# A change to a kernel

A Trainium2 kernel in raw Bass. Each change is traced through the code before it is run; then its result is given, and at the end why.

## The inputs

The reference program's inputs, by name, type and shape:

~~~text
r_dense_features: float32 [512, 128]
ids: int32 [512, 26]
tbl_0: float32 [1250, 128]
tbl_1: float32 [125000, 128]
tbl_2: float32 [12500, 128]
tbl_3: float32 [1000, 128]
tbl_4: float32 [1250, 128]
tbl_5: float32 [1250, 128]
tbl_6: float32 [1250, 128]
tbl_7: float32 [1250, 128]
tbl_8: float32 [1000, 128]
tbl_9: float32 [12500, 128]
tbl_10: float32 [1250, 128]
tbl_11: float32 [1250, 128]
tbl_12: float32 [12500, 128]
tbl_13: float32 [1250, 128]
tbl_14: float32 [1000, 128]
tbl_15: float32 [12500, 128]
tbl_16: float32 [1000, 128]
tbl_17: float32 [1250, 128]
tbl_18: float32 [12500, 128]
tbl_19: float32 [1000, 128]
tbl_20: float32 [12500, 128]
tbl_21: float32 [12500, 128]
tbl_22: float32 [1000, 128]
tbl_23: float32 [1000, 128]
tbl_24: float32 [1000, 128]
tbl_25: float32 [1000, 128]
W_top1: float32 [607, 512]
b_top1: float32 [512]
W_top2: float32 [512, 256]
b_top2: float32 [256]
W_top3: float32 [256, 1]
~~~

## The kernel

This version passes the check below.

~~~python
import concourse.bass as bass
from concourse import mybir
from contextlib import ExitStack
B, D = 512, 128
NTBL = 26
F = NTBL + 1
P = 128
NT = B // P
HID1, HID2 = 512, 256
NPAIR = F * (F - 1) // 2
NDIFF = (F - 1) // 2
FW = F + NDIFF
FROWS = 9
KT = F // FROWS
PK = FROWS * NDIFF
QUAD = 32
NQ = P // QUAD
HALF = QUAD // 2
GRP = 4
GROUPS = [(a, min(GRP, NTBL - a)) for a in range(0, NTBL, GRP)]
NG = len(GROUPS)
def pair_rows():
    rows = []
    for f in range(F):
        for d in range(1, NDIFF + 1):
            g = (f + d) % F
            lo, hi = min(f, g), max(f, g)
            rows.append(lo * F - lo * (lo + 1) // 2 + hi - lo - 1)
    return rows
def dlrm_tower(nc, ids, dense, tables, w1pairs, w1dense, b1, w2, b2, w3, out):
    fp32 = mybir.dt.float32
    i32 = mybir.dt.int32
    ALU = mybir.AluOpType
    ACT = mybir.ActivationFunctionType
    ctx = ExitStack()
    with ctx:
        def sb(name, shape, dt=fp32):
            return ctx.enter_context(nc.sbuf_tensor(name, shape, dt))
        def bank(name):
            return ctx.enter_context(nc.psum_tensor(name, [P, 512], fp32))
        def sem(name):
            return ctx.enter_context(nc.semaphore(name))
        gram_dram = nc.dram_tensor("gram_dram", [NT, F, FW, P], fp32, kind="Internal").ap()
        ids_sb = sb("ids_sb", [P, NT, NTBL], i32)
        dense_sb = sb("dense_sb", [P, NT, D])
        rows = sb("rows", [P, NT, NTBL, D])
        XT = sb("XT", [P, NT, P * F + QUAD - F])
        denseT = sb("denseT", [P, NT, P])
        gram = sb("gram", [P, 2, FW, QUAD])
        Z = sb("Z", [PK, NT, KT, P])
        w1p = sb("w1p", [PK, KT, HID1])
        w1d = sb("w1d", [P, 2, HID1])
        w1s = sb("w1s", [P, HID1])
        w2_sb = sb("w2_sb", [P, HID1 // P, HID2])
        w3_sb = sb("w3_sb", [P, HID2 // P])
        b1_sb = sb("b1_sb", [P, HID1 // P])
        b2_sb = sb("b2_sb", [P, HID2 // P])
        h1 = sb("h1", [P, 2, HID1 // P, P])
        h2 = sb("h2", [P, 2, HID2 // P, P])
        y_sb = sb("y_sb", [1, B])
        ident = sb("ident", [P, P])
        tp_bank = [bank("tp0"), bank("tp1")]
        gram_bank = [bank("gram0"), bank("gram1")]
        h1_bank = [bank("h1a"), bank("h1b")]
        h2_bank = bank("h2b")
        ids_in = sem("ids_in")
        dense_in = sem("dense_in")
        w1_in = sem("w1_in")
        w_in = sem("w_in")
        rows_in = [[sem(f"rows_in{t}_{j}") for j in range(NG)] for t in range(NT)]
        id_zero = sem("id_zero")
        ident_ready = sem("ident_ready")
        pad_ready = sem("pad_ready")
        w1s_ready = sem("w1s_ready")
        transposed = sem("transposed")
        xt_dve = sem("xt_dve")
        xt_act = sem("xt_act")
        gram_done = sem("gram_done")
        gram_dve = sem("gram_dve")
        gram_act = sem("gram_act")
        gram_out = [sem(f"gram_out{t}") for t in range(NT)]
        z_in = [sem(f"z_in{t}") for t in range(NT)]
        h1_done = sem("h1_done")
        h1_act = sem("h1_act")
        h1_dve = sem("h1_dve")
        h2_done = sem("h2_done")
        h2_act = sem("h2_act")
        y_done = sem("y_done")
        y_dve = sem("y_dve")
        out_done = sem("out_done")
        def fill(t, j):
            return 1 + t * NG + j
        def dve_fills(n):
            return (n + 1) // 2
        def act_fills(n):
            return n // 2
        def xt_view(t):
            return XT[:, t, 0:P * F].rearrange("d (s f) -> d f s", f=F)
        block = ctx.enter_context(nc.Block())
        @block.sync
        def _(sp):
            sp.dma_start(ids_sb[:, :, :], ids.rearrange("(t p) f -> p t f", p=P)).then_inc(ids_in, 16)
            sp.dma_start(dense_sb[:, :, :], dense.rearrange("(t p) d -> p t d", p=P)).then_inc(dense_in, 16)
            sp.dma_start(w1d[:, :, :], w1dense.rearrange("(a p) n -> p a n", p=P)).then_inc(w1_in, 16)
            sp.dma_start(w1p[:, :, :], w1pairs.rearrange("(k p) n -> p k n", p=PK)).then_inc(w_in, 16)
            sp.dma_start(w2_sb[:, :, :], w2.rearrange("(c p) n -> p c n", p=P)).then_inc(w_in, 16)
            sp.dma_start(b1_sb[:, :], b1).then_inc(w_in, 16)
            sp.dma_start(b2_sb[:, :], b2).then_inc(w_in, 16)
            sp.dma_start(w3_sb[:, :], w3).then_inc(w_in, 16)
            for t in range(NT):
                sp.wait_ge(gram_dve, t + 1)
                sp.wait_ge(gram_act, t + 1)
                for q in range(NQ):
                    sp.dma_start(gram_dram[t, :, :, q * QUAD:(q + 1) * QUAD],
                                 gram[q * QUAD:q * QUAD + F, t % 2, :, :]).then_inc(gram_out[t], 16)
                sp.wait_ge(gram_out[t], 16 * NQ)
                for k in range(KT):
                    f0 = k * FROWS
                    src = bass.AP(gram_dram.tensor, ((t * F + f0) * FW + f0 + 1) * P,
                                  [[(FW + 1) * P, FROWS], [P, NDIFF], [1, P]])
                    sp.dma_start(Z[:, t, k, :], src).then_inc(z_in[t], 16)
            sp.wait_ge(y_dve, NT)
            sp.dma_start(out, y_sb[:, :]).then_inc(out_done, 16)
            sp.wait_ge(out_done, 16)
        @block.gpsimd
        def _(pool):
            nc.gpsimd.memset(ident[:, :], 0.0).then_inc(id_zero, 1)
            pool.wait_ge(id_zero, 1)
            nc.gpsimd.affine_select(out=ident[:, :], in_=ident[:, :], compare_op=ALU.not_equal, fill=1.0,
                                    base=0, pattern=[[-1, P]], channel_multiplier=1).then_inc(ident_ready, 1)
            pool.wait_ge(ids_in, 16)
            for t in range(NT):
                for j, (a, n) in enumerate(GROUPS):
                    for f in range(a, a + n):
                        pool.indirect_dma_start(
                            rows[:, t, f, :], None, tables[f],
                            bass.IndirectOffsetOnAxis(ap=ids_sb[:, t, f:f + 1], axis=0)).then_inc(rows_in[t][j], 16)
        @block.tensor
        def _(pe):
            def transposes(t, j):
                n = fill(t, j)
                a, cnt = GROUPS[j]
                pe.wait_ge(rows_in[t][j], 16 * cnt)
                if n % 2 == 0:
                    pe.wait_ge(xt_dve, dve_fills(n))
                elif n > 1:
                    pe.wait_ge(xt_act, act_fills(n))
                for c in range(cnt):
                    last = nc.tensor.transpose(tp_bank[n % 2][:, c * P:(c + 1) * P], rows[:, t, a + c, :], ident[:, :])
                last.then_inc(transposed, 1)
            def grams(t):
                n = fill(t, NG)
                pe.wait_ge(xt_dve, dve_fills(n))
                pe.wait_ge(xt_act, act_fills(n))
                for h in range(2):
                    if t >= 1:
                        pe.wait_ge(gram_dve if h == 0 else gram_act, t)
                    for s in range(HALF):
                        for q in range(NQ):
                            p = QUAD * q + HALF * h + s
                            last = nc.tensor.matmul(
                                gram_bank[h][QUAD * q:QUAD * (q + 1), s * F:(s + 1) * F],
                                XT[:, t, p * F:p * F + QUAD], XT[:, t, p * F:(p + 1) * F], start=True, stop=True)
                    last.then_inc(gram_done, 1)
            def mlp(t):
                pe.wait_ge(z_in[t], 16 * KT)
                for m in range(HID1 // P):
                    if m % 2 == 0 and t >= 1:
                        pe.wait_ge(h1_act if m == 0 else h1_dve, t)
                    ps = h1_bank[m // 2][:, (m % 2) * P:(m % 2 + 1) * P]
                    nc.tensor.matmul(ps, w1s[:, m * P:(m + 1) * P], denseT[:, t, :], start=True, stop=False)
                    for k in range(KT):
                        last = nc.tensor.matmul(ps, w1p[:, k, m * P:(m + 1) * P], Z[:, t, k, :],
                                                start=False, stop=(k == KT - 1))
                    if m % 2:
                        last.then_inc(h1_done, 1)
                pe.wait_ge(h1_act, t + 1)
                pe.wait_ge(h1_dve, t + 1)
                if t >= 1:
                    pe.wait_ge(y_dve, t)
                for m in range(HID2 // P):
                    for k in range(HID1 // P):
                        last = nc.tensor.matmul(h2_bank[:, m * P:(m + 1) * P], w2_sb[:, k, m * P:(m + 1) * P],
                                                h1[:, t % 2, k, :], start=(k == 0), stop=(k == HID1 // P - 1))
                last.then_inc(h2_done, 1)
                pe.wait_ge(h2_act, t + 1)
                for k in range(HID2 // P):
                    last = nc.tensor.matmul(h2_bank[0:1, HID2:HID2 + P], w3_sb[:, k:k + 1], h2[:, t % 2, k, :],
                                            start=(k == 0), stop=(k == HID2 // P - 1))
                last.then_inc(y_done, 1)
            pe.wait_ge(ident_ready, 1)
            pe.wait_ge(dense_in, 16)
            for t in range(NT):
                last = nc.tensor.transpose(tp_bank[0][:, t * P:(t + 1) * P], dense_sb[:, t, :], ident[:, :])
            last.then_inc(transposed, 1)
            pe.wait_ge(pad_ready, 1)
            pe.wait_ge(w1s_ready, 1)
            pe.wait_ge(w_in, 16 * 5)
            for t in range(NT):
                for j in range(NG):
                    transposes(t, j)
                    if j == 2 and t >= 1:
                        mlp(t - 1)
                grams(t)
            mlp(NT - 1)
        @block.vector
        def _(dve):
            def empty_fill(t, j):
                n = fill(t, j)
                a, cnt = GROUPS[j]
                dve.wait_ge(transposed, n + 1)
                nc.vector.tensor_copy(xt_view(t)[:, 1 + a:1 + a + cnt, :],
                                      tp_bank[0][:, 0:cnt * P].rearrange("d (f s) -> d f s", f=cnt)).then_inc(xt_dve, 1)
            nc.vector.memset(XT[:, :, P * F:], 0.0).then_inc(pad_ready, 1)
            dve.wait_ge(transposed, 1)
            nc.vector.tensor_copy(XT[:, :, 0:P * F].rearrange("d t (s f) -> d t s f", f=F)[:, :, :, 0],
                                  tp_bank[0][:, :].rearrange("d (t s) -> d t s", t=NT))
            nc.vector.tensor_copy(denseT[:, :, :], tp_bank[0][:, :].rearrange("d (t s) -> d t s", t=NT)).then_inc(xt_dve, 1)
            dve.wait_ge(w1_in, 16)
            nc.vector.tensor_add(w1s[:, :], w1d[:, 0, :], w1d[:, 1, :]).then_inc(w1s_ready, 1)
            def h1_relu(t):
                dve.wait_ge(h1_done, 2 * t + 2)
                for m in (2, 3):
                    last = nc.vector.tensor_scalar(h1[:, t % 2, m, :], h1_bank[1][:, (m - 2) * P:(m - 1) * P],
                                                   b1_sb[:, m:m + 1], 0.0, ALU.add, ALU.max)
                last.then_inc(h1_dve, 1)
            def y_copy(t):
                dve.wait_ge(y_done, t + 1)
                nc.vector.tensor_copy(y_sb[0:1, t * P:(t + 1) * P], h2_bank[0:1, HID2:HID2 + P]).then_inc(y_dve, 1)
            dve.wait_ge(w_in, 16 * 5)
            for t in range(NT):
                for j in range(NG):
                    if fill(t, j) % 2 == 0:
                        empty_fill(t, j)
                    if j == 2 and t >= 1:
                        h1_relu(t - 1)
                        y_copy(t - 1)
                dve.wait_ge(gram_done, 2 * t + 1)
                if t >= 2:
                    dve.wait_ge(gram_out[t - 2], 16 * NQ)
                g = gram_bank[0][:, 0:HALF * F].rearrange("p (s g) -> p g s", g=F)
                nc.vector.tensor_copy(gram[:, t % 2, 0:F, 0:HALF], g)
                nc.vector.tensor_copy(gram[:, t % 2, F:FW, 0:HALF], g[:, 0:NDIFF, :]).then_inc(gram_dve, 1)
            h1_relu(NT - 1)
            y_copy(NT - 1)
        @block.scalar
        def _(act):
            def empty_fill(t, j):
                n = fill(t, j)
                a, cnt = GROUPS[j]
                act.wait_ge(transposed, n + 1)
                nc.scalar.copy(xt_view(t)[:, 1 + a:1 + a + cnt, :],
                               tp_bank[1][:, 0:cnt * P].rearrange("d (f s) -> d f s", f=cnt)).then_inc(xt_act, 1)
            def relus(t):
                act.wait_ge(h1_done, 2 * t + 1)
                for m in (0, 1):
                    last = nc.scalar.activation(h1[:, t % 2, m, :], h1_bank[0][:, m * P:(m + 1) * P], ACT.Relu,
                                                bias=b1_sb[:, m:m + 1])
                last.then_inc(h1_act, 1)
                act.wait_ge(h2_done, t + 1)
                for m in range(HID2 // P):
                    last = nc.scalar.activation(h2[:, t % 2, m, :], h2_bank[:, m * P:(m + 1) * P], ACT.Relu,
                                                bias=b2_sb[:, m:m + 1])
                last.then_inc(h2_act, 1)
            act.wait_ge(w_in, 16 * 5)
            for t in range(NT):
                for j in range(NG):
                    if fill(t, j) % 2:
                        empty_fill(t, j)
                    if j == 2 and t >= 1:
                        relus(t - 1)
                act.wait_ge(gram_done, 2 * t + 2)
                if t >= 2:
                    act.wait_ge(gram_out[t - 2], 16 * NQ)
                g = gram_bank[1][:, 0:HALF * F].rearrange("p (s g) -> p g s", g=F)
                nc.scalar.copy(gram[:, t % 2, 0:F, HALF:], g)
                nc.scalar.copy(gram[:, t % 2, F:FW, HALF:], g[:, 0:NDIFF, :]).then_inc(gram_act, 1)
            relus(NT - 1)
def kernel(**inputs):
    import numpy as np
    import concourse.bacc as bacc
    from concourse import mybir as mb
    from concourse.bass_utils import run_bass_kernel_spmd
    nc = bacc.Bacc("TRN2", target_bir_lowering=False, num_devices=1)
    w1 = np.asarray(inputs["W_top1"])
    laid = {
        "ids": np.asarray(inputs["ids"]),
        "dense": np.asarray(inputs["r_dense_features"]),
        "w1pairs": w1[D:D + NPAIR][pair_rows()],
        "w1dense": np.concatenate([w1[0:D], w1[D + NPAIR:]], axis=0),
        "b1": np.asarray(inputs["b_top1"]).reshape(HID1 // P, P).T,
        "w2": np.asarray(inputs["W_top2"]),
        "b2": np.asarray(inputs["b_top2"]).reshape(HID2 // P, P).T,
        "w3": np.asarray(inputs["W_top3"]).reshape(HID2 // P, P).T,
    }
    for f in range(NTBL):
        laid[f"tbl_{f}"] = np.asarray(inputs[f"tbl_{f}"])
    arrays, aps = {}, {}
    for name, a in laid.items():
        a = np.ascontiguousarray(a)
        arrays[f"in_{name}"] = a
        aps[name] = nc.dram_tensor(f"in_{name}", a.shape, mb.dt.from_np(a.dtype), kind="ExternalInput").ap()
    out = nc.dram_tensor("out_0", (1, B), mb.dt.float32, kind="ExternalOutput").ap()
    dlrm_tower(nc, aps["ids"], aps["dense"], [aps[f"tbl_{f}"] for f in range(NTBL)], aps["w1pairs"],
               aps["w1dense"], aps["b1"], aps["w2"], aps["b2"], aps["w3"], out)
    r = run_bass_kernel_spmd(nc, [arrays], core_ids=[0])
    return r.results[0]["out_0"].reshape(B, 1)
~~~

## The check

Each version is built for the chip and then run in the instruction-level simulator with its race detector on. The run must end, and the outputs must be finite and agree with the reference within bounds. A version can fail by a data race, a semaphore race, a deadlock, NaN or inf, wrong values, a read of memory that it has not written, or a refusal by the build. The simulator fills memory that was never written with NaN and refuses most reads of bytes that still belong to an earlier tile.

## Change 1, to the kernel above

~~~diff
--- before.py
+++ after.py
@@ -2,11 +2,24 @@
 from concourse import mybir
 from contextlib import ExitStack
 B, D = 512, 128
-NTBL = 26
+ROWS = [1250, 125000, 12500, 1000, 1250, 1250, 1250, 1250, 1000, 12500, 1250, 1250, 12500, 1250, 1000, 12500,
+        1000, 1250, 12500, 1000, 12500, 12500, 1000, 1000, 1000, 1000]
+NTBL = len(ROWS)
 F = NTBL + 1
 P = 128
 NT = B // P
+HOT = [f for f in range(NTBL) if ROWS[f] == min(ROWS)]
+COLD = [f for f in range(NTBL) if f not in HOT]
+ORDER = HOT + COLD
+NH, NC = len(HOT), len(COLD)
+HROWS = min(ROWS)
+HJ = 8
+HP = HROWS // HJ
+ACT_J = [6, 7]
+DVE_J = [j for j in range(HJ) if j not in ACT_J]
+PE_J = [0, 1, 6, 2, 3, 7, 4, 5]
 HID1, HID2 = 512, 256
+M1, M2 = HID1 // P, HID2 // P
 NPAIR = F * (F - 1) // 2
 NDIFF = (F - 1) // 2
 FW = F + NDIFF
@@ -15,20 +28,27 @@
 PK = FROWS * NDIFF
 QUAD = 32
 NQ = P // QUAD
-HALF = QUAD // 2
+SPB = 8
+NB = QUAD // SPB
 GRP = 4
-GROUPS = [(a, min(GRP, NTBL - a)) for a in range(0, NTBL, GRP)]
+GROUPS = [(a, min(GRP, NC - a)) for a in range(0, NC, GRP)]
 NG = len(GROUPS)
+FILLS = [(t, j) for t in range(NT) for j in range(NG)]
+W_LOADS = 5
+def due(o):
+    return max(0, (7 * o) // 5)
 def pair_rows():
+    place = [0] + [1 + t for t in ORDER]
     rows = []
     for f in range(F):
         for d in range(1, NDIFF + 1):
-            g = (f + d) % F
-            lo, hi = min(f, g), max(f, g)
+            a, b = place[f], place[(f + d) % F]
+            lo, hi = min(a, b), max(a, b)
             rows.append(lo * F - lo * (lo + 1) // 2 + hi - lo - 1)
     return rows
 def dlrm_tower(nc, ids, dense, tables, w1pairs, w1dense, b1, w2, b2, w3, out):
     fp32 = mybir.dt.float32
+    fp32r = mybir.dt.float32r
     i32 = mybir.dt.int32
     ALU = mybir.AluOpType
     ACT = mybir.ActivationFunctionType
@@ -42,42 +62,70 @@
             return ctx.enter_context(nc.semaphore(name))
         gram_dram = nc.dram_tensor("gram_dram", [NT, F, FW, P], fp32, kind="Internal").ap()
         ids_sb = sb("ids_sb", [P, NT, NTBL], i32)
+        ids_f = sb("ids_f", [P, NT, NH])
+        idsT = sb("idsT", [NH, B], fp32r)
         dense_sb = sb("dense_sb", [P, NT, D])
-        rows = sb("rows", [P, NT, NTBL, D])
-        XT = sb("XT", [P, NT, P * F + QUAD - F])
+        rows = sb("rows", [P, NT, NC, D])
+        XT = sb("XT", [P, NT, P, QUAD])
         denseT = sb("denseT", [P, NT, P])
-        gram = sb("gram", [P, 2, FW, QUAD])
+        table = sb("table", [HP, 2, HJ, D])
+        high = sb("high", [HP, 2, HJ, D], fp32r)
+        low = sb("low", [HP, 2, HJ, D], fp32r)
+        onehot = sb("onehot", [HP, HJ, B], fp32r)
+        dist = sb("dist", [HP, 2, B])
+        row_id = sb("row_id", [HP, HJ])
+        row_id_i = sb("row_id_i", [HP, HJ], i32)
+        minus_row_id = sb("minus_row_id", [HP, HJ])
+        gram = sb("gram", [P, 2, 2, FW, QUAD])
         Z = sb("Z", [PK, NT, KT, P])
         w1p = sb("w1p", [PK, KT, HID1])
         w1d = sb("w1d", [P, 2, HID1])
         w1s = sb("w1s", [P, HID1])
-        w2_sb = sb("w2_sb", [P, HID1 // P, HID2])
-        w3_sb = sb("w3_sb", [P, HID2 // P])
-        b1_sb = sb("b1_sb", [P, HID1 // P])
-        b2_sb = sb("b2_sb", [P, HID2 // P])
-        h1 = sb("h1", [P, 2, HID1 // P, P])
-        h2 = sb("h2", [P, 2, HID2 // P, P])
+        w2_sb = sb("w2_sb", [P, M1, HID2])
+        w3_sb = sb("w3_sb", [P, M2])
+        b1_sb = sb("b1_sb", [P, M1])
+        b2_sb = sb("b2_sb", [P, M2])
+        h1 = sb("h1", [P, M1, P])
+        h2 = sb("h2", [P, M2, P])
         y_sb = sb("y_sb", [1, B])
         ident = sb("ident", [P, P])
+        ident_r = sb("ident_r", [NH, NH], fp32r)
         tp_bank = [bank("tp0"), bank("tp1")]
         gram_bank = [bank("gram0"), bank("gram1")]
         h1_bank = [bank("h1a"), bank("h1b")]
         h2_bank = bank("h2b")
+        look_bank = gram_bank
+        bcast_bank = h1_bank
+        idsT_bank = h2_bank
+        bcast_act_bank = bank("bcast_act")
         ids_in = sem("ids_in")
         dense_in = sem("dense_in")
+        table_in = [sem("table_in0"), sem("table_in1")]
         w1_in = sem("w1_in")
         w_in = sem("w_in")
         rows_in = [[sem(f"rows_in{t}_{j}") for j in range(NG)] for t in range(NT)]
         id_zero = sem("id_zero")
         ident_ready = sem("ident_ready")
+        iota_ready = sem("iota_ready")
+        row_id_ready = sem("row_id_ready")
+        ids_f_ready = sem("ids_f_ready")
+        idsT_ready = sem("idsT_ready")
+        idsT_used = sem("idsT_used")
         pad_ready = sem("pad_ready")
         w1s_ready = sem("w1s_ready")
+        high_ready = sem("high_ready")
+        low_ready = sem("low_ready")
+        bcast_ready = sem("bcast_ready")
+        bcast_act_ready = sem("bcast_act_ready")
+        dist_ready = sem("dist_ready")
+        hot_dve = sem("hot_dve")
+        hot_act = sem("hot_act")
+        hot_used = sem("hot_used")
+        look_out = sem("look_out")
         transposed = sem("transposed")
-        xt_dve = sem("xt_dve")
-        xt_act = sem("xt_act")
+        xt_in = sem("xt_in")
         gram_done = sem("gram_done")
-        gram_dve = sem("gram_dve")
-        gram_act = sem("gram_act")
+        gram_in = sem("gram_in")
         gram_out = [sem(f"gram_out{t}") for t in range(NT)]
         z_in = [sem(f"z_in{t}") for t in range(NT)]
         h1_done = sem("h1_done")
@@ -88,31 +136,34 @@
         y_done = sem("y_done")
         y_dve = sem("y_dve")
         out_done = sem("out_done")
-        def fill(t, j):
-            return 1 + t * NG + j
-        def dve_fills(n):
-            return (n + 1) // 2
-        def act_fills(n):
-            return n // 2
-        def xt_view(t):
-            return XT[:, t, 0:P * F].rearrange("d (s f) -> d f s", f=F)
+        def slots(t):
+            return XT[:, t, :, :].rearrange("d (r a) f -> d f a r", a=2)
         block = ctx.enter_context(nc.Block())
         @block.sync
         def _(sp):
+            def load_table(o):
+                if o >= 2:
+                    sp.wait_ge(low_ready, o - 1)
+                sp.dma_start(table[:, o % 2, :, :],
+                             tables[HOT[o]].rearrange("(p j) d -> p j d", j=HJ)).then_inc(table_in[o % 2], 16)
             sp.dma_start(ids_sb[:, :, :], ids.rearrange("(t p) f -> p t f", p=P)).then_inc(ids_in, 16)
+            load_table(0)
             sp.dma_start(dense_sb[:, :, :], dense.rearrange("(t p) d -> p t d", p=P)).then_inc(dense_in, 16)
+            load_table(1)
             sp.dma_start(w1d[:, :, :], w1dense.rearrange("(a p) n -> p a n", p=P)).then_inc(w1_in, 16)
             sp.dma_start(w1p[:, :, :], w1pairs.rearrange("(k p) n -> p k n", p=PK)).then_inc(w_in, 16)
             sp.dma_start(w2_sb[:, :, :], w2.rearrange("(c p) n -> p c n", p=P)).then_inc(w_in, 16)
             sp.dma_start(b1_sb[:, :], b1).then_inc(w_in, 16)
             sp.dma_start(b2_sb[:, :], b2).then_inc(w_in, 16)
             sp.dma_start(w3_sb[:, :], w3).then_inc(w_in, 16)
+            for o in range(2, NH):
+                load_table(o)
             for t in range(NT):
-                sp.wait_ge(gram_dve, t + 1)
-                sp.wait_ge(gram_act, t + 1)
+                sp.wait_ge(gram_in, NB * (t + 1))
                 for q in range(NQ):
-                    sp.dma_start(gram_dram[t, :, :, q * QUAD:(q + 1) * QUAD],
-                                 gram[q * QUAD:q * QUAD + F, t % 2, :, :]).then_inc(gram_out[t], 16)
+                    c = 64 * (q % 2) + QUAD * (q // 2)
+                    sp.dma_start(gram_dram[t, :, :, c:c + QUAD],
+                                 gram[q * QUAD:q * QUAD + F, t % 2, q % 2, :, :]).then_inc(gram_out[t], 16)
                 sp.wait_ge(gram_out[t], 16 * NQ)
                 for k in range(KT):
                     f0 = k * FROWS
@@ -125,46 +176,71 @@
         @block.gpsimd
         def _(pool):
             nc.gpsimd.memset(ident[:, :], 0.0).then_inc(id_zero, 1)
+            nc.gpsimd.iota(row_id_i[:, :], pattern=[[1, HJ]], base=0, channel_multiplier=HJ).then_inc(iota_ready, 1)
             pool.wait_ge(id_zero, 1)
             nc.gpsimd.affine_select(out=ident[:, :], in_=ident[:, :], compare_op=ALU.not_equal, fill=1.0,
                                     base=0, pattern=[[-1, P]], channel_multiplier=1).then_inc(ident_ready, 1)
             pool.wait_ge(ids_in, 16)
             for t in range(NT):
                 for j, (a, n) in enumerate(GROUPS):
-                    for f in range(a, a + n):
+                    for c in range(a, a + n):
                         pool.indirect_dma_start(
-                            rows[:, t, f, :], None, tables[f],
-                            bass.IndirectOffsetOnAxis(ap=ids_sb[:, t, f:f + 1], axis=0)).then_inc(rows_in[t][j], 16)
+                            rows[:, t, c, :], None, tables[COLD[c]],
+                            bass.IndirectOffsetOnAxis(ap=ids_sb[:, t, NH + c:NH + c + 1], axis=0)
+                        ).then_inc(rows_in[t][j], 16)
         @block.tensor
         def _(pe):
-            def transposes(t, j):
-                n = fill(t, j)
+            def transposes(n):
+                t, j = FILLS[n - 1]
                 a, cnt = GROUPS[j]
                 pe.wait_ge(rows_in[t][j], 16 * cnt)
-                if n % 2 == 0:
-                    pe.wait_ge(xt_dve, dve_fills(n))
-                elif n > 1:
-                    pe.wait_ge(xt_act, act_fills(n))
+                if n >= 2:
+                    pe.wait_ge(xt_in, n - 1)
                 for c in range(cnt):
                     last = nc.tensor.transpose(tp_bank[n % 2][:, c * P:(c + 1) * P], rows[:, t, a + c, :], ident[:, :])
                 last.then_inc(transposed, 1)
+            def broadcast_ids(o):
+                select = ident_r[:, o:o + 1].to_broadcast([NH, HP])
+                if o >= 1:
+                    pe.wait_ge(dist_ready, len(ACT_J) * o)
+                nc.tensor.matmul(bcast_act_bank[0:HP, :], select, idsT[:, :], start=True,
+                                 stop=True).then_inc(bcast_act_ready, 1)
+                if o >= 2:
+                    pe.wait_ge(hot_dve, len(DVE_J) * (o - 1))
+                nc.tensor.matmul(bcast_bank[o % 2][0:HP, :], select, idsT[:, :], start=True,
+                                 stop=True).then_inc(bcast_ready, 1)
+            def lookup(o):
+                pe.wait_ge(low_ready, o + 1)
+                if o >= 2:
+                    pe.wait_ge(look_out, o - 1)
+                for i, j in enumerate(PE_J):
+                    if j in ACT_J:
+                        pe.wait_ge(hot_act, len(ACT_J) * o + ACT_J.index(j) + 1)
+                    else:
+                        pe.wait_ge(hot_dve, len(DVE_J) * o + DVE_J.index(j) + 1)
+                    nc.tensor.matmul(look_bank[o % 2][:, :], high[:, o % 2, j, :], onehot[:, j, :],
+                                     start=(i == 0), stop=False)
+                    last = nc.tensor.matmul(look_bank[o % 2][:, :], low[:, o % 2, j, :], onehot[:, j, :],
+                                            start=False, stop=(i == HJ - 1))
+                    last.then_inc(hot_used, 1)
             def grams(t):
-                n = fill(t, NG)
-                pe.wait_ge(xt_dve, dve_fills(n))
-                pe.wait_ge(xt_act, act_fills(n))
-                for h in range(2):
-                    if t >= 1:
-                        pe.wait_ge(gram_dve if h == 0 else gram_act, t)
-                    for s in range(HALF):
-                        for q in range(NQ):
-                            p = QUAD * q + HALF * h + s
+                pe.wait_ge(xt_in, 1 + (t + 1) * NG)
+                pe.wait_ge(look_out, NH)
+                for i in range(NB):
+                    n = NB * t + i
+                    if n >= 2:
+                        pe.wait_ge(gram_in, n - 1)
+                    for s in range(SPB):
+                        for b in range(2):
+                            slot = 2 * (QUAD * b + SPB * i + s)
                             last = nc.tensor.matmul(
-                                gram_bank[h][QUAD * q:QUAD * (q + 1), s * F:(s + 1) * F],
-                                XT[:, t, p * F:p * F + QUAD], XT[:, t, p * F:(p + 1) * F], start=True, stop=True)
+                                gram_bank[n % 2][64 * b:64 * (b + 1), s * 2 * F:(s + 1) * 2 * F],
+                                XT[:, t, slot:slot + 2, :].rearrange("d a f -> d (a f)"),
+                                XT[:, t, slot:slot + 2, 0:F], start=True, stop=True)
                     last.then_inc(gram_done, 1)
             def mlp(t):
                 pe.wait_ge(z_in[t], 16 * KT)
-                for m in range(HID1 // P):
+                for m in range(M1):
                     if m % 2 == 0 and t >= 1:
                         pe.wait_ge(h1_act if m == 0 else h1_dve, t)
                     ps = h1_bank[m // 2][:, (m % 2) * P:(m % 2 + 1) * P]
@@ -178,104 +254,185 @@
                 pe.wait_ge(h1_dve, t + 1)
                 if t >= 1:
                     pe.wait_ge(y_dve, t)
-                for m in range(HID2 // P):
-                    for k in range(HID1 // P):
+                for m in range(M2):
+                    for k in range(M1):
                         last = nc.tensor.matmul(h2_bank[:, m * P:(m + 1) * P], w2_sb[:, k, m * P:(m + 1) * P],
-                                                h1[:, t % 2, k, :], start=(k == 0), stop=(k == HID1 // P - 1))
+                                                h1[:, k, :], start=(k == 0), stop=(k == M1 - 1))
                 last.then_inc(h2_done, 1)
                 pe.wait_ge(h2_act, t + 1)
-                for k in range(HID2 // P):
-                    last = nc.tensor.matmul(h2_bank[0:1, HID2:HID2 + P], w3_sb[:, k:k + 1], h2[:, t % 2, k, :],
-                                            start=(k == 0), stop=(k == HID2 // P - 1))
+                for k in range(M2):
+                    last = nc.tensor.matmul(h2_bank[0:1, HID2:HID2 + P], w3_sb[:, k:k + 1], h2[:, k, :],
+                                            start=(k == 0), stop=(k == M2 - 1))
                 last.then_inc(y_done, 1)
             pe.wait_ge(ident_ready, 1)
+            pe.wait_ge(ids_f_ready, 1)
+            for t in range(NT):
+                last = nc.tensor.transpose(idsT_bank[0:NH, t * P:(t + 1) * P], ids_f[:, t, :], ident[:, :])
+            last.then_inc(idsT_ready, 1)
+            pe.wait_ge(idsT_used, 1)
+            broadcast_ids(0)
             pe.wait_ge(dense_in, 16)
             for t in range(NT):
                 last = nc.tensor.transpose(tp_bank[0][:, t * P:(t + 1) * P], dense_sb[:, t, :], ident[:, :])
             last.then_inc(transposed, 1)
+            for o in range(NH):
+                if o + 1 < NH:
+                    broadcast_ids(o + 1)
+                lookup(o)
+                for n in range(due(o - 1), due(o)):
+                    transposes(1 + n)
             pe.wait_ge(pad_ready, 1)
             pe.wait_ge(w1s_ready, 1)
-            pe.wait_ge(w_in, 16 * 5)
-            for t in range(NT):
-                for j in range(NG):
-                    transposes(t, j)
-                    if j == 2 and t >= 1:
-                        mlp(t - 1)
-                grams(t)
-            mlp(NT - 1)
+            pe.wait_ge(w_in, 16 * W_LOADS)
+            grams(0)
+            grams(1)
+            for n in range(due(NH - 1), 3 * NG):
+                transposes(1 + n)
+            grams(2)
+            mlp(0)
+            transposes(1 + 3 * NG)
+            transposes(2 + 3 * NG)
+            mlp(1)
+            for n in range(3 * NG + 2, 4 * NG):
+                transposes(1 + n)
+            grams(3)
+            mlp(2)
+            mlp(3)
         @block.vector
         def _(dve):
-            def empty_fill(t, j):
-                n = fill(t, j)
-                a, cnt = GROUPS[j]
-                dve.wait_ge(transposed, n + 1)
-                nc.vector.tensor_copy(xt_view(t)[:, 1 + a:1 + a + cnt, :],
-                                      tp_bank[0][:, 0:cnt * P].rearrange("d (f s) -> d f s", f=cnt)).then_inc(xt_dve, 1)
-            nc.vector.memset(XT[:, :, P * F:], 0.0).then_inc(pad_ready, 1)
-            dve.wait_ge(transposed, 1)
-            nc.vector.tensor_copy(XT[:, :, 0:P * F].rearrange("d t (s f) -> d t s f", f=F)[:, :, :, 0],
-                                  tp_bank[0][:, :].rearrange("d (t s) -> d t s", t=NT))
-            nc.vector.tensor_copy(denseT[:, :, :], tp_bank[0][:, :].rearrange("d (t s) -> d t s", t=NT)).then_inc(xt_dve, 1)
-            dve.wait_ge(w1_in, 16)
-            nc.vector.tensor_add(w1s[:, :], w1d[:, 0, :], w1d[:, 1, :]).then_inc(w1s_ready, 1)
-            def h1_relu(t):
+            def lower_part(o):
+                dve.wait_ge(high_ready, o + 1)
+                nc.vector.tensor_tensor(low[:, o % 2, :, :], table[:, o % 2, :, :],
+                                        high[:, o % 2, :, :].bitcast(fp32), ALU.subtract).then_inc(low_ready, 1)
+            def compare(o):
+                dve.wait_ge(bcast_ready, o + 1)
+                for j in DVE_J:
+                    if o >= 1:
+                        dve.wait_ge(hot_used, HJ * (o - 1) + PE_J.index(j) + 1)
+                    nc.vector.tensor_scalar(onehot[:, j, :], bcast_bank[o % 2][0:HP, :], row_id[:, j:j + 1], None,
+                                            ALU.is_equal).then_inc(hot_dve, 1)
+            def empty_grams(t):
+                if t >= 2:
+                    dve.wait_ge(gram_out[t - 2], 16 * NQ)
+                for i in range(NB):
+                    n = NB * t + i
+                    dve.wait_ge(gram_done, n + 1)
+                    for a in range(2):
+                        g = gram_bank[n % 2][:, 0:SPB * 2 * F].rearrange("p (s a g) -> p a g s", a=2, g=F)[:, a]
+                        dst = gram[:, t % 2, a, :, i * SPB:(i + 1) * SPB]
+                        nc.vector.tensor_copy(dst[:, 0:F, :], g)
+                        last = nc.vector.tensor_copy(dst[:, F:FW, :], g[:, 0:NDIFF, :])
+                    last.then_inc(gram_in, 1)
+            def relu_half(t):
                 dve.wait_ge(h1_done, 2 * t + 2)
                 for m in (2, 3):
-                    last = nc.vector.tensor_scalar(h1[:, t % 2, m, :], h1_bank[1][:, (m - 2) * P:(m - 1) * P],
+                    last = nc.vector.tensor_scalar(h1[:, m, :], h1_bank[1][:, (m - 2) * P:(m - 1) * P],
                                                    b1_sb[:, m:m + 1], 0.0, ALU.add, ALU.max)
                 last.then_inc(h1_dve, 1)
             def y_copy(t):
                 dve.wait_ge(y_done, t + 1)
                 nc.vector.tensor_copy(y_sb[0:1, t * P:(t + 1) * P], h2_bank[0:1, HID2:HID2 + P]).then_inc(y_dve, 1)
-            dve.wait_ge(w_in, 16 * 5)
-            for t in range(NT):
-                for j in range(NG):
-                    if fill(t, j) % 2 == 0:
-                        empty_fill(t, j)
-                    if j == 2 and t >= 1:
-                        h1_relu(t - 1)
-                        y_copy(t - 1)
-                dve.wait_ge(gram_done, 2 * t + 1)
-                if t >= 2:
-                    dve.wait_ge(gram_out[t - 2], 16 * NQ)
-                g = gram_bank[0][:, 0:HALF * F].rearrange("p (s g) -> p g s", g=F)
-                nc.vector.tensor_copy(gram[:, t % 2, 0:F, 0:HALF], g)
-                nc.vector.tensor_copy(gram[:, t % 2, F:FW, 0:HALF], g[:, 0:NDIFF, :]).then_inc(gram_dve, 1)
-            h1_relu(NT - 1)
-            y_copy(NT - 1)
+            dve.wait_ge(iota_ready, 1)
+            nc.vector.tensor_copy(row_id[:, :], row_id_i[:, :]).then_inc(row_id_ready, 1)
+            dve.wait_ge(row_id_ready, 1)
+            nc.vector.tensor_scalar(minus_row_id[:, :], row_id[:, :], -1.0, None, ALU.mult).then_inc(row_id_ready, 1)
+            dve.wait_ge(ident_ready, 1)
+            nc.vector.tensor_copy(ident_r[:, :], ident[0:NH, 0:NH])
+            dve.wait_ge(ids_in, 16)
+            nc.vector.tensor_copy(ids_f[:, :, :], ids_sb[:, :, 0:NH]).then_inc(ids_f_ready, 1)
+            dve.wait_ge(idsT_ready, 1)
+            nc.vector.tensor_copy(idsT[:, :], idsT_bank[0:NH, :]).then_inc(idsT_used, 1)
+            nc.vector.memset(XT[:, :, :, F:].rearrange("d t p f -> d (t p) f"), 0.0).then_inc(pad_ready, 1)
+            lower_part(0)
+            for o in range(NH):
+                compare(o)
+                if o + 1 < NH:
+                    lower_part(o + 1)
+            dve.wait_ge(w1_in, 16)
+            nc.vector.tensor_add(w1s[:, :], w1d[:, 0, :], w1d[:, 1, :]).then_inc(w1s_ready, 1)
+            dve.wait_ge(w_in, 16 * W_LOADS)
+            empty_grams(0)
+            empty_grams(1)
+            empty_grams(2)
+            relu_half(0)
+            y_copy(0)
+            relu_half(1)
+            y_copy(1)
+            empty_grams(3)
+            relu_half(2)
+            y_copy(2)
+            relu_half(3)
+            y_copy(3)
         @block.scalar
         def _(act):
-            def empty_fill(t, j):
-                n = fill(t, j)
+            def empty_fill(n):
+                t, j = FILLS[n - 1]
                 a, cnt = GROUPS[j]
                 act.wait_ge(transposed, n + 1)
-                nc.scalar.copy(xt_view(t)[:, 1 + a:1 + a + cnt, :],
-                               tp_bank[1][:, 0:cnt * P].rearrange("d (f s) -> d f s", f=cnt)).then_inc(xt_act, 1)
+                f = 1 + NH + a
+                nc.scalar.copy(slots(t)[:, f:f + cnt],
+                               tp_bank[n % 2][:, 0:cnt * P].rearrange("d (f a r) -> d f a r", f=cnt, a=2)).then_inc(xt_in, 1)
+            def higher_part(o):
+                act.wait_ge(table_in[o % 2], 16 * (o // 2 + 1))
+                if o >= 2:
+                    act.wait_ge(hot_used, HJ * (o - 1))
+                nc.scalar.copy(high[:, o % 2, :, :], table[:, o % 2, :, :]).then_inc(high_ready, 1)
+            def compare(o):
+                act.wait_ge(bcast_act_ready, o + 1)
+                for i, j in enumerate(ACT_J):
+                    if o >= 1:
+                        act.wait_ge(hot_act, len(ACT_J) * (o - 1) + i + 1)
+                    nc.scalar.activation(dist[:, i, :], bcast_act_bank[0:HP, :], ACT.Abs,
+                                         bias=minus_row_id[:, j:j + 1]).then_inc(dist_ready, 1)
+                for i, j in enumerate(ACT_J):
+                    n = len(ACT_J) * o + i
+                    act.wait_ge(dist_ready, n + 1)
+                    if o >= 1:
+                        act.wait_ge(hot_used, HJ * (o - 1) + PE_J.index(j) + 1)
+                    nc.scalar.activation(onehot[:, j, :], dist[:, i, :], ACT.Relu, bias=1.0,
+                                         scale=-1.0).then_inc(hot_act, 1)
+            def empty_lookup(o):
+                act.wait_ge(hot_used, HJ * (o + 1))
+                nc.scalar.copy(XT[:, :, :, 1 + o].rearrange("d t (r a) -> d t a r", a=2),
+                               look_bank[o % 2][:, :].rearrange("d (t a r) -> d t a r", t=NT, a=2)).then_inc(look_out, 1)
             def relus(t):
                 act.wait_ge(h1_done, 2 * t + 1)
                 for m in (0, 1):
-                    last = nc.scalar.activation(h1[:, t % 2, m, :], h1_bank[0][:, m * P:(m + 1) * P], ACT.Relu,
+                    last = nc.scalar.activation(h1[:, m, :], h1_bank[0][:, m * P:(m + 1) * P], ACT.Relu,
                                                 bias=b1_sb[:, m:m + 1])
                 last.then_inc(h1_act, 1)
                 act.wait_ge(h2_done, t + 1)
-                for m in range(HID2 // P):
-                    last = nc.scalar.activation(h2[:, t % 2, m, :], h2_bank[:, m * P:(m + 1) * P], ACT.Relu,
+                for m in range(M2):
+                    last = nc.scalar.activation(h2[:, m, :], h2_bank[:, m * P:(m + 1) * P], ACT.Relu,
                                                 bias=b2_sb[:, m:m + 1])
                 last.then_inc(h2_act, 1)
-            act.wait_ge(w_in, 16 * 5)
-            for t in range(NT):
-                for j in range(NG):
-                    if fill(t, j) % 2:
-                        empty_fill(t, j)
-                    if j == 2 and t >= 1:
-                        relus(t - 1)
-                act.wait_ge(gram_done, 2 * t + 2)
-                if t >= 2:
-                    act.wait_ge(gram_out[t - 2], 16 * NQ)
-                g = gram_bank[1][:, 0:HALF * F].rearrange("p (s g) -> p g s", g=F)
-                nc.scalar.copy(gram[:, t % 2, 0:F, HALF:], g)
-                nc.scalar.copy(gram[:, t % 2, F:FW, HALF:], g[:, 0:NDIFF, :]).then_inc(gram_act, 1)
-            relus(NT - 1)
+            higher_part(0)
+            act.wait_ge(row_id_ready, 2)
+            for o in range(NH):
+                compare(o)
+                if o == 0:
+                    act.wait_ge(transposed, 1)
+                    src = tp_bank[0][:, :].rearrange("d (t a r) -> d t a r", t=NT, a=2)
+                    nc.scalar.copy(XT[:, :, :, 0].rearrange("d t (r a) -> d t a r", a=2), src)
+                    nc.scalar.copy(denseT[:, :, :], tp_bank[0][:, :].rearrange("d (t s) -> d t s", t=NT)).then_inc(xt_in, 1)
+                if o + 1 < NH:
+                    higher_part(o + 1)
+                if o >= 1:
+                    empty_lookup(o - 1)
+                    for n in range(due(o - 2), due(o - 1)):
+                        empty_fill(1 + n)
+            empty_lookup(NH - 1)
+            for n in range(due(NH - 2), 3 * NG):
+                empty_fill(1 + n)
+            act.wait_ge(w_in, 16 * W_LOADS)
+            relus(0)
+            empty_fill(1 + 3 * NG)
+            empty_fill(2 + 3 * NG)
+            relus(1)
+            for n in range(3 * NG + 2, 4 * NG):
+                empty_fill(1 + n)
+            relus(2)
+            relus(3)
 def kernel(**inputs):
     import numpy as np
     import concourse.bacc as bacc
@@ -284,14 +441,14 @@
     nc = bacc.Bacc("TRN2", target_bir_lowering=False, num_devices=1)
     w1 = np.asarray(inputs["W_top1"])
     laid = {
-        "ids": np.asarray(inputs["ids"]),
+        "ids": np.asarray(inputs["ids"])[:, ORDER],
         "dense": np.asarray(inputs["r_dense_features"]),
         "w1pairs": w1[D:D + NPAIR][pair_rows()],
         "w1dense": np.concatenate([w1[0:D], w1[D + NPAIR:]], axis=0),
-        "b1": np.asarray(inputs["b_top1"]).reshape(HID1 // P, P).T,
+        "b1": np.asarray(inputs["b_top1"]).reshape(M1, P).T,
         "w2": np.asarray(inputs["W_top2"]),
-        "b2": np.asarray(inputs["b_top2"]).reshape(HID2 // P, P).T,
-        "w3": np.asarray(inputs["W_top3"]).reshape(HID2 // P, P).T,
+        "b2": np.asarray(inputs["b_top2"]).reshape(M2, P).T,
+        "w3": np.asarray(inputs["W_top3"]).reshape(M2, P).T,
     }
     for f in range(NTBL):
         laid[f"tbl_{f}"] = np.asarray(inputs[f"tbl_{f}"])
~~~

### Trace

1. Hunks in order.
- Constants: `ROWS`, `HOT`, `COLD`, `ORDER`, HP/HJ, `ACT_J`, `DVE_J`, `PE_J`, `SPB`, `FILLS`, `due`; `pair_rows` goes through `place`.
- Buffers: `rows` shrinks to NC, `XT` gets 32-wide slots, new `table/high/low/onehot/dist/row_id*`, `gram` gets an axis, h1/h2 become single, new bank `bcast_act`, three bank aliases.
- Semaphores: `xt_in`, `gram_in`, `look_out`, `hot_*` and others replace the DVE/ACT pairs.
- sync: `load_table`, new gram store. gpsimd: `iota`, gathers for COLD only.
- tensor: `broadcast_ids`, `lookup`, paired grams, new order. vector: compare, `lower_part`, all gram evacuation. scalar: high part, compare, lookup and fill evacuation.
- host: ids columns permuted by `ORDER`.

2. Constants. Value 1000 stands at 3, 8, 14, 16, 19, 22, 23, 24, 25, so NH=9, NC=17, NG=5, 20 fills. HP=125. `due` for -1..8 is 0,0,1,2,4,5,7,8,9,11. The real tables have those row counts: the printed inputs agree with `ROWS`.

3. Space. Per partition in bytes: XT 65536, rows 34816, table+high+low 24576, gram 20480, onehot 16384, Z+w1p 12288, dist/w1d/w2 12288, idsT/dense/denseT/w1s/h1/y 12288, the rest about 2260. The sum is near 200900, below about 208 KiB by about 12 KB. PSUM: 2+2+2+1+1 = 8 banks, exactly all. Semaphores stay below the 256 on the core, of which some are reserved.

4. Are ids ready and in place? `ids_f` waits `ids_in`; four transposes give [9,128] slices of h2_bank; DVE copies to `idsT` and increments `idsT_used`; PE waits it. `ident_r` carries no increment, but is an earlier DVE instruction than the one signalling `idsT_used`, and the queue is strict FIFO. `row_id` is waited at 1 before DVE reads it back, which the drain alone would not make safe; `minus_row_id` is waited at 2 by ACT.

5. Is the one-hot right? `iota` gives 8p+j; the table load is "(p j) d", row 8p+j. Ids below 1000 need ten bits, and the selector is 1.0, so float32r keeps them if it keeps a modest mantissa. DVE gives is_equal; ACT gives Relu(1-|id-row|), which is 1 or 0 for integers. `low = table - high` restores what rounding dropped. Both operands of every float32r matmul are float32r tensors written by engines under that dtype. Contraction is 125, output [128,512] is one bank. Whether 125 stationary columns with step 0 meet every float32r rule, the Trainium skill does not say.

6. Buffer reuse in the hot loop.
- table: `load_table(2)` waits low_ready 1, and lower_part(0) had waited high_ready 1, so both readers are finished. Since load o+2 starts only after `table_in[o%2]` was consumed, its increments cannot meet the earlier wait.
- high[0] for o=2: hot_used 8 = lookup(0) ended, itself behind low_ready 1. low[0] for o=2 follows through high_ready 3.
- onehot[6]: PE index 2, ACT at o=1 waits hot_used 3. onehot[5]: DVE waits 8. Both match `PE_J`.
- dist: hot_act waits guard overwrite; dist_ready guards the read-back.
- bcast_act: dist_ready 2·o. bcast bank o%2: hot_dve 6(o-1), so compare(o-2) is over. look bank: look_out o-1 covers empty_lookup(o-2).
No two engines hold one bank at once here.

7. Can the loop lock? PE: bcast(0), dense, bcast(1), lookup(0), bcast(2), lookup(1), fill 1, ... ACT compare(1) needs bcast_act 2 and lookup(0), both earlier on PE than bcast(2), which needs dist_ready 4. higher_part(2) needs lookup(0) and table 2, which needs low_ready 1. DVE lower_part(1) needs higher_part(1), run after ACT compare(0). Middle, o=5: fills 6 and 7; fill 7 waits xt_in 6, fill 5, emptied in ACT iteration 5 after empty_lookup(4): reachable, since compare(5), higher_part(6) and it need only lookup(4). Last, o=8: fill 11 waits xt_in 10, fill 9, emptied in ACT iteration 8 after empty_lookup(7). It moves.

8. Fill banks. Fill n takes tp_bank[n%2] and waits xt_in n-1. Dense makes xt_in 1, fill k makes it k+1, so fill n-2 is out; fill 2 waits 1, set by the second of the two dense copies. ACT empties fills 1..9 in the loop, then 10..15, relus(0), 16, 17, relus(1), 18..20; PE issues in the same order around mlp. Fill 18 waits xt_in 17, fill 16, emptied after relus(0): no cycle.

9. XT content. Source "(a r)" column 64a+r goes to slot 2r+a, for dense, lookup and cold alike. Columns 27..31 come from the memset, waited through pad_ready. grams(0) waits xt_in 6 (five fills), look_out 9; grams(3) waits 21. Every column has a writer.

10. Grams. slot = 2(32b+8i+s); lhsT has 64 columns, rhs 2·27 = 54; output [64,54] at partitions 64b, columns up to 432 of 512. Each is start and stop alone, so cleared bits harm nothing. Moving is 3-D while output is 2-D; the element counts agree at 54, and the printed code shows no stricter builder test. Row block a against column block a is the wanted diagonal: DVE splits "(s a g)", SP takes quadrant q with axis q%2. Sample is 64(q%2)+32(q//2)+8i+s, equal to `c` plus offset. Correct. Garbage cross blocks are never stored.

11. Bank and gram reuse. PE waits gram_in n-1, so group n-2 is out; DVE waits gram_done n+1. gram[t%2] waits gram_out[t-2] 64. SP waits gram_in 4(t+1). Since DVE runs empty_grams 0,1,2 ahead of relu_half(0), and PE runs grams(2) ahead of mlp(0), the orders agree; grams(3) likewise follows mlp(1) on both.

12. Single h1/h2: relus(t) write h1 after h1_done from mlp(t), issued after the reads of mlp(t-1), and matmuls complete in order. h2 is written after h2_done t+1, later than the y matmuls of t-1. h2_bank waits y_dve t. h1_bank's old compare readers ended before lookup(8) could start.

13. Weights: `place` maps positions to original features, matching slots 1+o and 1+NH+c; ids columns NH+c pair with COLD[c]. `bias=1.0` is an immediate; the Trainium skill's ScalarE page has Abs and Relu as filler in every set.

14. No fault was found. The riskiest new access is the reuse of `high`/`low` against lookup, closed by `act.wait_ge(hot_used, HJ * (o - 1))`. What remains is builder legality of the float32r matmuls and the 3-D moving operand. A pass is expected.

Verdict before the run: it passes the check (chance of passing: 77 in 100).

### Result

The version passed the check.

## Why change 1 passed

A near version failed with a data race:

~~~text
PsumBankConflict: PSUM bank conflict (core 0): Activation READ(h1a) and the earlier DVE READ(h1a) both use PSUM bank 4, partitions 0-31, and nothing orders them: the earlier instruction is DVE instruction #13 and engine Activation is only synchronized with DVE instructions through #5.
[cut]
~~~

From that version to this one:

~~~diff
--- before.py
+++ after.py
@@ -98,4 +98,5 @@
         bcast_bank = h1_bank
         idsT_bank = h2_bank
+        bcast_act_bank = bank("bcast_act")
         ids_in = sem("ids_in")
         dense_in = sem("dense_in")
@@ -116,4 +117,5 @@
         low_ready = sem("low_ready")
         bcast_ready = sem("bcast_ready")
+        bcast_act_ready = sem("bcast_act_ready")
         dist_ready = sem("dist_ready")
         hot_dve = sem("hot_dve")
@@ -199,9 +201,13 @@
                 last.then_inc(transposed, 1)
             def broadcast_ids(o):
+                select = ident_r[:, o:o + 1].to_broadcast([NH, HP])
+                if o >= 1:
+                    pe.wait_ge(dist_ready, len(ACT_J) * o)
+                nc.tensor.matmul(bcast_act_bank[0:HP, :], select, idsT[:, :], start=True,
+                                 stop=True).then_inc(bcast_act_ready, 1)
                 if o >= 2:
                     pe.wait_ge(hot_dve, len(DVE_J) * (o - 1))
-                    pe.wait_ge(dist_ready, len(ACT_J) * (o - 1))
-                nc.tensor.matmul(bcast_bank[o % 2][0:HP, :], ident_r[:, o:o + 1].to_broadcast([NH, HP]), idsT[:, :],
-                                 start=True, stop=True).then_inc(bcast_ready, 1)
+                nc.tensor.matmul(bcast_bank[o % 2][0:HP, :], select, idsT[:, :], start=True,
+                                 stop=True).then_inc(bcast_ready, 1)
             def lookup(o):
                 pe.wait_ge(low_ready, o + 1)
@@ -373,8 +379,9 @@
                 nc.scalar.copy(high[:, o % 2, :, :], table[:, o % 2, :, :]).then_inc(high_ready, 1)
             def compare(o):
-                act.wait_ge(bcast_ready, o + 1)
+                act.wait_ge(bcast_act_ready, o + 1)
                 for i, j in enumerate(ACT_J):
-                    n = len(ACT_J) * o + i
-                    nc.scalar.activation(dist[:, i, :], bcast_bank[o % 2][0:HP, :], ACT.Abs,
+                    if o >= 1:
+                        act.wait_ge(hot_act, len(ACT_J) * (o - 1) + i + 1)
+                    nc.scalar.activation(dist[:, i, :], bcast_act_bank[0:HP, :], ACT.Abs,
                                          bias=minus_row_id[:, j:j + 1]).then_inc(dist_ready, 1)
                 for i, j in enumerate(ACT_J):
~~~

The place that could most easily have broken is the broadcast of the ids, which two engines read at the same time: DVE for `DVE_J`, Activation for `ACT_J`.

Here `broadcast_ids` issues two matmuls. One fills `bcast_act_bank` and signals `bcast_act_ready`, read only by Activation. The other fills `bcast_bank[o % 2]`, an alias of `h1_bank`, read only by DVE in this phase. The refills are held by `pe.wait_ge(dist_ready, len(ACT_J) * o)` and `pe.wait_ge(hot_dve, len(DVE_J) * (o - 1))`.

The near version had one matmul and one `bcast_ready`. Both `compare` functions waited for it and then read `bcast_bank[o % 2]`, with nothing between the two readers. The message names this: Activation READ(h1a) and DVE READ(h1a) in bank 4, partitions 0-31, DVE instruction #13 against a sync through #5. The pair is likely the two compares of one even `o`.

The deciding rule is that two engines may not access one bank and quadrant unordered, two reads included. The message and the Trainium skill's PSUM page agree on it. That page measured ScalarE and VectorE reads colliding on a chip; this kernel was not run on one.

Later, Activation reads h1a in `relus`, but the chain `hot_dve`, PE, `h1_done` puts that after the DVE compares.

The trace in hindsight. The forecast was right. Step 6 decided it: it gave each broadcast bank its own refill wait and found that "No two engines hold one bank at once here". It did not say that the separate `bcast_act_bank` is what makes this true, and step 14 ranked the `high`/`low` reuse above it.

Step 12 is false in "ended before lookup(8) could start": `lookup(8)` starts its matmuls after `hot_dve` 49, for j=0, and waits for 54, the last compare of h1a, only before its final pair, j=5. The conclusion holds, since `mlp(0)` is issued later.

Step 5 left float32r legality, and step 10 the 3-D moving operand, to the builder; the pass settles both for the build and simulator only.

To carry over. When a change splits reads of one PSUM result between VectorE and ScalarE, check that each engine has its own bank or its own quadrants of it, or that a semaphore orders the two reads; a shared wait on the producing matmul orders neither reader against the other.
